# Decoder layer: gated recurrence and two expert-routed feed-forward stages

A Trainium2 kernel in raw Bass, and a series of changes to it. Each change is traced through the code, then its result is given.

The kernel programs the five engines directly and orders them by counted semaphores. Four batches of 512 tokens first pass through a normalised, gated scan and an output projection. Meanwhile ACT squares the sixteen expert matrices through the four slots of `raw`, which lie on bytes that `ctxw` takes over in batches 2 and 3. The rows are then gathered into 19 blocks by token id, passed through one of four experts in the pipelined `step2` of PE, ACT, DVE and GpSimd, and routed to the top two of eight experts for `step3`. During `step2`, SP loads expert matrices 0 to 11 into `stage`, ACT writes their scaled high halves into `wm` and DVE the remainders, with `w_hi` and `w_lo` handing the buffer back.

## The inputs

The reference program's inputs, by name, type and shape:

~~~text
x: float32 [4, 512, 512]
itok_BxS_13_99985: int32 [4, 512]
ctx_2048: float32 [4, 512, 512]
L0_attn_Wi: float32 [512, 512]
L0_attn_Wf: float32 [512, 512]
L0_attn_Wg: float32 [512, 512]
L0_attn_g_norm_weight: float32 [512]
L0_attn_Wo: float32 [512, 512]
L0_ffn_gate_w: float32 [512, 8]
L0_ffn_fc1_w: float32 [8, 512, 512]
L0_ffn_fc1_b: float32 [8, 512]
L0_ffn_fc2_w: float32 [8, 512, 512]
L0_ffn_fc2_b: float32 [8, 512]
L0_ffn_alpha: float32 [8]
~~~

## The kernel

This version passes the check below. Parts that the changes do not touch are left out, as marked.

~~~python
import concourse.bass as bass
from concourse import mybir
from contextlib import ExitStack
P = 128
D = 512
C = D // P
BATCH, SEQ = 4, 512
TOK = BATCH * SEQ
ROWS = TOK + P
TB = SEQ // P
T16 = TOK // P
E2, E3, TOPK = 4, 8, 2
NB2 = (TOK + E2 * (P - 1)) // P
NB3 = (TOK * TOPK + E3 * (P - 1)) // P
GROUP = 8
GROUPS = -(-TOPK * NB2 // GROUP)
PER_EXPERT = 25000 // E2
EPS = 1e-5
FIT = 14
SHARE_SCALE = 2.0 ** 14
X_SCALE = 16.0
def decoder_layer(nc, x, tid, ctxT, wiT, wfT, wgT, gnorm, woT, gate_w, expert_w, fc1_b, fc2_b, alpha, out):
    f32, f32r, bf16, f16, i32 = (mybir.dt.float32, mybir.dt.float32r, mybir.dt.bfloat16,
                                 mybir.dt.float16, mybir.dt.int32)
    ALU = mybir.AluOpType
    ACT = mybir.ActivationFunctionType
    AX = mybir.AxisListType
    ds = bass.ds
    BASE = 16512
    REG_C, REG_A, REG_B = BASE, BASE + 65536, BASE + 2 * 65536
    REG_D, END = BASE + 3 * 65536, 229344
    top = {}
    def at(region, name, shape, dt):
        size = 4
        for n in shape[1:]:
            size *= n
        if dt in (bf16, f16):
            size //= 2
        off = top.get(region, region[0])
        t = nc.alloc_sbuf_tensor_at(name, shape, dt, offset=off)
        top[region] = off + (size + 31) // 32 * 32
        assert top[region] <= region[1], (name, top[region], region)
        return t
# ... lines 44 to 97 left out
    undo_i = at(d, "scales_undone_i", [P, 3], i32)
    wscale = at(d, "scale_of_matrix", [P, 2 * E3], f32)
    undo = at(d, "undo", [P, 2], f32)
    b1t = at(d, "fc1_bias_tile", [P, E3 * D // P], f32)
    c1 = (REG_C, REG_A, "ctx")
    ctxw = at(c1, "ctx_w", [P, E2, 2, C, D], f32r)
    craw = (REG_C + 32768, REG_A, "raw")
    raw = at(craw, "attn_raw", [P, 4, C, D], f32)
    attw = at((REG_A, REG_B, "attn"), "attn_w", [P, 4, 2, C, D], f32r)
    wm = at((REG_A, REG_D, "experts"), "expert_w", [P, 2 * E3, 2, C, D], f16)
    b1 = (REG_B, REG_D, "attn_act")
    xn = at(b1, "x_norm", [P, TB, D], f32)
    xT = at(b1, "x_norm_T", [P, 2, C, SEQ], f32r)
    oT = at(b1, "mixed_T", [P, 2, C, SEQ], f32r)
    XRES = top[b1]
    xres = at(b1, "x_residual", [P, TB, D], f32)
    gate, keep, sig_i, inp, state, sig_o, gsq, mixed = (
        at(b1, n, [P, SEQ], f32) for n in
        ("gate", "one_minus_gate", "sigmoid_i", "scan_input", "scan_state", "sigmoid_o", "g_squared", "mixed"))
    onehot2 = nc.alloc_sbuf_tensor_at("onehot_rows2", [P, T16, P], f16, offset=XRES)
    after2 = nc.alloc_sbuf_tensor_at("block_masks2", [P, NB2, E2 - 1], f32, offset=XRES + 6144)
    onehotb2 = nc.alloc_sbuf_tensor_at("onehot_blocks2", [P, T16, NB2], f16, offset=XRES + 2 * T16 * P)
    b2 = (REG_B + 32768, REG_D, "ctx_act")
    x1g = at(b2, "x1_rows", [P, 4, D], f32)
    x2n = at(b2, "x1_norm", [P, D], f32)
    x2T = at(b2, "x1_norm_T", [P, 2, C, P], f32r)
    sil = at(b2, "silu_z", [P, D], f32)
    hh = at(b2, "hidden2", [P, D], f32)
    hT = at(b2, "hidden2_T", [P, 2, C, P], f32r)
    x2b = at(b2, "x2_rows", [P, 2, D], f32)
    x3b = at(b2, "x2_norm", [P, 2, D], f32)
# ... lines 129 to 161 left out
    bank = [nc.alloc_psum_tensor(f"bank{n}", [P, 512], f32) for n in range(8)]
# ... lines 163 to 165 left out
    x1_rows = nc.dram_tensor("x1_rows_dram", [ROWS, D], f32, kind="Internal").ap()
    x3_rows = nc.dram_tensor("x3_rows_dram", [ROWS, D], f32, kind="Internal").ap()
    ctx = ExitStack()
    with ctx:
        def sem(name):
            return ctx.enter_context(nc.semaphore(name))
        def wait(eng, s, value):
            if not (isinstance(value, int) and value <= 0):
                eng.wait_ge(s, value)
# ... lines 175 to 196 left out
        x1g_in = [sem(f"x1g_in{n}") for n in range(4)]
        stats2 = sem("stats2"); mean2 = sem("mean2"); var2 = sem("var2"); rstd2 = sem("rstd2"); x2n_done = sem("x2n_done")
        xt2_done = sem("xt2_done"); x2T_hi = sem("x2T_hi"); x2T_lo = sem("x2T_lo")
        z2_done = sem("z2_done"); sil_done = sem("sil_done"); h2_done = sem("h2_done")
        ht2_done = sem("ht2_done"); hT_hi = sem("hT_hi"); hT_lo = sem("hT_lo")
        y2_done = sem("y2_done"); x2_done = sem("x2_done"); stats3 = sem("stats3"); mean3 = sem("mean3")
        var3 = sem("var3"); rstd3_done = sem("rstd3_done"); x3_done = sem("x3_done")
        t3_done = sem("t3_done"); x3T_done = sem("x3T_done"); lg_done = sem("lg_done")
        x2_stored = sem("x2_stored"); x3_stored = sem("x3_stored")
        bias_in = sem("bias_in"); bias_tile_in = sem("bias_tile_in")
        pre_in = [sem(f"pre_in{n}") for n in range(4)]
        measured = sem("measured"); sums_done = sem("sums_done"); sums_spread = sem("sums_spread")
        bounds_done = sem("bounds_done"); roots_done = sem("roots_done"); scales_done = sem("scales_done")
        wraw_in = sem("wraw_in"); w_hi = sem("w_hi"); w_lo = sem("w_lo")
        raw13_in = sem("raw13_in"); raw14_in = sem("raw14_in"); raw15_in = sem("raw15_in")
        w_scaled = sem("w_scaled"); w_lo_pool = sem("w_lo_pool")
        root3_done = sem("root3_done")
        xg_in = [sem(f"xg_in{n}") for n in range(4)]
        idx3_set = sem("idx3_set"); idx3_out_set = sem("idx3_out_set")
        xt3_done = sem("xt3_done"); xgT_hi = sem("xgT_hi"); xgT_lo = sem("xgT_lo"); z3_done = sem("z3_done"); hb_done = sem("hb_done")
        hg_done = sem("hg_done"); ht3_done = sem("ht3_done"); hgT_hi = sem("hgT_hi"); hgT_lo = sem("hgT_lo"); y3_done = sem("y3_done")
        yb_done = sem("yb_done"); yw_done = sem("yw_done"); added = sem("added")
        def one(ap):
            return ap.rearrange("p a n -> p (a n)")
        def one2(ap):
            return ap.rearrange("p a c n -> p (a c n)")
        def first(b):
            return isinstance(b, int) and b == 0
        h_scale = scale_i[:, 2:3].bitcast(f32)
        block = ctx.enter_context(nc.Block())
        x_v = x.rearrange("(n p) d -> p n d", p=P)
        x1_v = x1_rows.rearrange("(n p) d -> p n d", p=P)
        def weights(w):
            return w.rearrange("(c p) n -> p c n", p=P)
        def matrix(m):
            return weights(expert_w[ds(m * D, D), :])
        @block.sync
        def _(sp):
# ... lines 235 to 244 left out
            for rows in (x1_rows, x3_rows, out):
                sp.dma_start(rows[TOK:ROWS, :], stage[:, 0, :]).then_inc(spare_done, 16)
            sp.wait_ge(spare_done, 48)
            def batch(b, last):
                if not first(b):
                    sp.wait_ge(ctx_hi, 4 * b)
                    sp.wait_ge(ctx_lo, 4 * b)
                sp.dma_start(stage[:, :, :], weights(ctxT[ds(b * D, D), :])).then_inc(ctx_in, 16)
                if not last:
                    sp.wait_ge(t_done, C * (b + 1))
                    sp.dma_start(xn[:, :, :], x_v[:, ds((b + 1) * TB, TB), :]).then_inc(x_in, 16)
                if not first(b):
                    stores(b - 1)
                    sp.wait_ge(x1_stored, 16 * TB * b)
                else:
                    sp.wait_ge(hot2_used, T16)
                    sp.wait_ge(eb2_done, 1)
                sp.dma_start(xres[:, :, :], x_v[:, ds(b * TB, TB), :]).then_inc(res_in, 16)
            def stores(b):
                for t in range(TB):
                    sp.wait_ge(x1_done, TB * b + t + 1)
                    sp.dma_start(x1_v[:, ds(b * TB + t, 1), :], xres[:, t:t + 1, :]).then_inc(x1_stored, 16)
            batch(0, False)
            with sp.Fori(1, BATCH - 1) as b:
                batch(b, False)
            batch(BATCH - 1, True)
            stores(BATCH - 1)
            sp.wait_ge(ctx_hi, C * E2)
            sp.wait_ge(ctx_lo, C * E2)
            sp.dma_start(stage[:, :, :], matrix(0)).then_inc(wraw_in, 16)
            with sp.Fori(1, 13) as m:
                sp.wait_ge(w_lo, m)
                sp.dma_start(stage[:, :, :], matrix(m)).then_inc(wraw_in, 16)
            sp.wait_ge(y2_done, NB2)
            sp.dma_start(raw13[:, :, :], matrix(13)).then_inc(raw13_in, 16)
            sp.wait_ge(x2_stored, 16 * NB2)
            sp.wait_ge(x3_stored, 16 * NB2)
            sp.dma_start(raw14[:, :, :], matrix(14)).then_inc(raw14_in, 16)
            sp.dma_start(bias1[:, :, :], fc1_b.partition_broadcast(P)).then_inc(bias_in, 16)
            sp.dma_start(bias2[:, :, :], fc2_b.partition_broadcast(P)).then_inc(bias_in, 16)
            sp.wait_ge(w_lo_pool, 1)
            sp.dma_start(stage[:, :, :], matrix(15)).then_inc(raw15_in, 16)
        @block.gpsimd
        def _(pool):
# ... lines 289 to 293 left out
            pool.memset(zero_n[:, :], 0.0).then_inc(filled, 1)
            pool.memset(stage[:, 0, :], 0.0).then_inc(zeroed, 1)
            pool.iota(iota[:, :], [[1, P]], base=0, channel_multiplier=0,
                      allow_small_or_imprecise_dtypes=True).then_inc(filled, 1)
# ... lines 298 to 306 left out
            def root1(b):
                pool.wait_ge(var1, b + 1)
                pool.tensor_tensor(rstd[:, :], veps[:, :], minus_half[:, :], ALU.pow).then_inc(rstd1, 1)
            def root_ms(b):
                pool.wait_ge(ms_done, b + 1)
                pool.tensor_tensor(rms[:, :], ms[:, :], minus_half[:, :], ALU.pow).then_inc(rms_done, 1)
# ... lines 313 to 319 left out
            def waited():
                pool.sem_inc(turns, 1)
            def rows(dst, k, table, j, done, count):
                pool.tensor_copy(dst[:, k:k + 1], table[:, ds(j, 1)]).then_inc(done, 1)
                pool.wait_ge(done, count)
            def gather2(j, k):
# ... lines 326 to 331 left out
            def root2(j):
                pool.wait_ge(var2, j + 1)
                pool.tensor_tensor(rstd[:, 0:1], veps[:, 0:1], minus_half[:, 0:1], ALU.pow).then_inc(rstd2, 1)
# ... lines 335 to 353 left out
            pool.wait_ge(row2_done, 1)
            pool.wait_ge(x1_stored, 16 * T16)
            gather2(0, 0)
            gather2(1, 1)
# ... lines 358 to 362 left out
            def step2(j, k):
                static = isinstance(j, int)
                if not static or j + 2 < NB2:
                    root2(j + 2)
                if not static or j + 3 < NB2:
                    gather2(j + 3, (k + 3) % 4)
                if not static or 1 <= j <= NB2:
                    scatter_x2(j - 1, (k - 1) % 4)
                    root3(j - 1)
                if not static or j >= 2:
                    scatter_x3(j - 2, (k - 2) % 4)
# ... lines 374 to 380 left out
            def low_of_scaled(m, scaled, n):
                pool.wait_ge(w_scaled, n + 1)
                pool.tensor_tensor(one2(wm[:, m:m + 1, 1, :, :]), scaled[:, :, :].rearrange("p c n -> p (c n)"),
                                   one2(wm[:, m:m + 1, 0, :, :]), ALU.subtract).then_inc(w_lo_pool, 1)
            low_of_scaled(12, stage, 0)
            low_of_scaled(13, raw13, 1)
# ... lines 387 to 421 left out
        def _(pe):
            pe.wait_ge(consts, 2)
            def three(dst, lhs_hi, lhs_lo, rhs, n, last):
                pe.matmul(dst, lhs_lo, rhs[0], start=(n == 0), stop=False)
                pe.matmul(dst, lhs_hi, rhs[0], start=False, stop=False)
                return pe.matmul(dst, lhs_hi, rhs[1], start=False, stop=last)
# ... lines 428 to 439 left out
            def units(b):
                pe.wait_ge(xT_hi, C * (b + 1))
                pe.wait_ge(xT_lo, C * (b + 1))
                for e in range(C):
                    u = C * b + e
                    if first(b) and e == 0:
                        pe.wait_ge(raw_lo, 1)
                    wait(pe, keep_done, u)
                    wait(pe, gate_done, u)
                    project(ps_f, 0, e).then_inc(f_done, 1)
                    if first(b) and e == 0:
                        pe.wait_ge(raw_lo, 2)
                    wait(pe, isig_done, u)
                    project(ps_i, 1, e).then_inc(i_done, 1)
                    if e > 0:
                        square_sums(u - 1, e - 1)
                    if first(b) and e == 0:
                        pe.wait_ge(raw_lo, 3)
                    wait(pe, gsq_done, u)
                    project(ps_g, 2, e).then_inc(g_done, 1)
                    if first(b) and e == 1:
                        pe.wait_ge(hot2, 1)
                        for t in range(T16):
                            pe.matmul(ps_route[:, 0:NB2], onehot2[:, t, :], onehotb2[:, t, :],
                                      start=(t == 0), stop=(t == T16 - 1)).then_inc(hot2_used, 1)
            def turn_x(b, c):
                n = C * b + c
# ... lines 467 to 472 left out
            def out_project(b, t):
                n = TB * b + t
                pe.wait_ge(oT_hi, C * (b + 1))
                pe.wait_ge(oT_lo, C * (b + 1))
                if t >= 2:
                    wait(pe, x1_done, n - 1)
# ... lines 479 to 483 left out
            def between(b):
                turn_x(b, 0)
                square_sums(C * b - 1, C - 1)
                turn_x(b, 1)
                out_project(b - 1, 0)
                turn_x(b, 2)
                out_project(b - 1, 1)
                turn_x(b, 3)
                out_project(b - 1, 2)
                out_project(b - 1, 3)
            def ranks(masks, n, done):
                pe.matmul(ps_route[:, 0:n], before[:, :], masks, start=True, stop=True)
                pe.matmul(ps_route[:, n:2 * n], ones_b[:, :], masks, start=True, stop=True).then_inc(done, 1)
# ... lines 497 to 519 left out
            def expert_of(table, table_done, j, n):
                pe.wait_ge(table_done, 1)
                return pe.value_load(table[0:1, ds(j, 1)], min_val=0, max_val=n - 1)
            def turn4(dst, src, done):
                for c in range(C):
                    last = pe.transpose(dst[:, c * P:(c + 1) * P], src[:, c * P:(c + 1) * P], ident[:, :])
                last.then_inc(done, 1)
            def turn_in2(j):
                pe.wait_ge(x2n_done, j + 1)
                wait(pe, x2T_lo, j)
                wait(pe, x2T_hi, j)
                turn4(ps_xt, x2n, xt2_done)
            def step2(j, k):
                static = isinstance(j, int)
                if not static or j < NB2:
                    exp_in = expert_of(eb2, eb2_done, j, E2)
                    pe.wait_ge(x2T_lo, j + 1)
                    pe.wait_ge(x2T_hi, j + 1)
                    wait(pe, h2_done, j)
                    expert2(ps_h, x2T, exp_in).then_inc(z2_done, 1)
                if not static or j + 1 < NB2:
                    turn_in2(j + 1)
                if not static or 3 <= j:
                    pe.wait_ge(x3T_done, j - 2)
                    for c in range(C):
                        last = pe.matmul(ps_lg[:, ds((j - 3) * E3, E3)], x3T[:, c, :], gatew[:, c, :],
                                         start=(c == 0), stop=(c == C - 1))
                    last.then_inc(lg_done, 1)
                if not static or 1 <= j <= NB2:
                    exp_out = expert_of(eb2, eb2_done, j - 1, E2)
                    pe.wait_ge(hT_lo, j)
                    pe.wait_ge(hT_hi, j)
                    wait(pe, x2_done, j - 1)
                    expert2(ps_o, hT, exp_out).then_inc(y2_done, 1)
                if not static or j < NB2:
                    pe.wait_ge(h2_done, j + 1)
                    wait(pe, hT_lo, j)
                    wait(pe, hT_hi, j)
                    turn4(ps_ht, hh, ht2_done)
                if not static or 2 <= j < NB2 + 2:
                    pe.wait_ge(x3_done, j - 1)
                    wait(pe, x3T_done, j - 2)
                    turn4(ps_x3t, x3b[:, k % 2, :], t3_done)
# ... lines 563 to 591 left out
            def step3(j, k):
                static = isinstance(j, int)
                if not static or j < NB3:
# ... lines 595 to 597 left out
                    if static and j == 0:
                        pe.wait_ge(w_lo, E3)
                    expert3(ps_h, xgT, 0, exp_in).then_inc(z3_done, 1)
                if not static or j + 1 < NB3:
# ... lines 602 to 605 left out
                if not static or 1 <= j:
# ... lines 607 to 609 left out
                    if static and j == 1:
                        pe.wait_ge(w_lo, 2 * E3 - 2)
                        pe.wait_ge(w_lo_pool, 2)
                    expert3(ps_o, hgT, E3, exp_out).then_inc(y3_done, 1)
# ... lines 614 to 626 left out
        def _(act):
# ... lines 628 to 634 left out
            def load_matrix(m):
                act.dma_start(raw[:, m % 4, :, :], matrix(m)).then_inc(pre_in[m % 4], 16)
            def measure(m):
                act.wait_ge(pre_in[m % 4], 16 * (m // 4 + 1))
                act.activation(raw[:, m % 4, :, :], raw[:, m % 4, :, :], ACT.Square,
                               accum_out=sqs[:, m:m + 1]).then_inc(measured, 1)
                if m + 4 < 2 * E3:
                    act.wait_ge(measured, m + 1)
                    load_matrix(m + 4)
            def units(b):
                for e in range(C):
                    u = C * b + e
                    act.wait_ge(f_done, u + 1)
                    wait(act, state_done, u)
                    act.activation(gate[:, :], ps_f[:, :], ACT.Sigmoid).then_inc(gate_done, 1)
                    wait(act, inp_done, u)
                    act.activation(keep[:, :], ps_f[:, :], ACT.Sigmoid, scale=-1.0).then_inc(keep_done, 1)
                    if e == 0:
                        act.wait_ge(ctx_in, 16 * (b + 1))
                    act.wait_ge(i_done, u + 1)
                    wait(act, isig_done, u)
                    act.activation(sig_i[:, :], ps_i[:, :], ACT.Sigmoid).then_inc(sigi_done, 1)
                    act.activation(one(ctxw[:, ds(b, 1), 0, e, :]), stage[:, e, :], ACT.Copy).then_inc(ctx_hi, 1)
                    if isinstance(b, int) and u in MEASURES:
                        measure(MEASURES[u][0])
                    act.wait_ge(state_done, u + 1)
                    wait(act, go_done, u)
                    act.activation(sig_o[:, :], state[:, :], ACT.Sigmoid).then_inc(sigo_done, 1)
                    act.wait_ge(mixed_done, u + 1)
                    wait(act, y_done, TB * b)
                    act.activation(oT[:, 0, e, :], mixed[:, :], ACT.Copy).then_inc(oT_hi, 1)
                    wait(act, ss_done, u)
                    act.activation(gsq[:, :], ps_g[:, :], ACT.Square).then_inc(gsq_done, 1)
                    if first(b) and e == 0:
                        act.wait_ge(raw_lo, 4)
                        for m in range(4):
                            load_matrix(m)
                    if isinstance(b, int) and u in MEASURES:
                        measure(MEASURES[u][1])
            def between(b):
                for c in range(C):
                    act.wait_ge(t_done, C * b + c + 1)
                    act.wait_ge(g_done, C * b)
                    act.activation(xT[:, 0, c, :], ps_t[c % 2][:, :], ACT.Copy).then_inc(xT_hi, 1)
            MEASURES = {1: (0, 1), 2: (2, 3), 3: (4, 5), 4: (9, 10), 5: (11, 12), 6: (13, 14)}
            units(0)
            between(1)
            for m in (6, 7, 8):
                measure(m)
            units(1)
            measure(15)
            act.wait_ge(bias_tile_in, 16)
            act.activation(b1t[:, :], b1t[:, :], ACT.Square, accum_out=sqs[:, 2 * E3:2 * E3 + 1]).then_inc(measured, 1)
            with act.Fori(2, BATCH) as b:
                between(b)
                units(b)
            def step2(j, k, split):
                static = isinstance(j, int)
                if not static or j < NB2:
                    act.wait_ge(z2_done, j + 1)
                    wait(act, h2_done, j)
                    act.activation(sil[:, :], ps_h[:, :], ACT.Silu).then_inc(sil_done, 1)
                if not static or j + 1 < NB2:
                    turn_in2(j + 1)
                if not static or 2 <= j:
                    act.wait_ge(rstd3_done, j - 1)
                    act.wait_ge(x2_done, j - 1)
                    wait(act, x3_stored, 16 * (j - 3) if not static or j > 3 else 0)
                    wait(act, t3_done, j - 3)
                    act.activation(x3b[:, k % 2, :], x2b[:, k % 2, :], ACT.Identity, bias=shift3[:, :],
                                   scale=rstd3[:, :]).then_inc(x3_done, 1)
                if not static or j < NB2:
                    act.wait_ge(ht2_done, j + 1)
                    wait(act, y2_done, j)
                    act.activation(hT[:, 0, :, :].rearrange("p c q -> p (c q)"), ps_ht[:, :], ACT.Copy).then_inc(hT_hi, 1)
                if split is not None:
                    act.wait_ge(wraw_in, 16 * (split + 1))
                    act.wait_ge(scales_done, 1)
                    act.activation(one2(wm[:, ds(split, 1), 0, :, :]), stage[:, :, :].rearrange("p c n -> p (c n)"),
                                   ACT.Copy, scale=wscale[:, ds(split, 1)]).then_inc(w_hi, 1)
                if not static or j >= 2:
                    act.wait_ge(t3_done, j - 1)
                    wait(act, lg_done, j - 2)
                    act.activation(x3T[:, :, :].rearrange("p c q -> p (c q)"), ps_x3t[:, :], ACT.Copy).then_inc(x3T_done, 1)
            def turn_in2(j):
                act.wait_ge(xt2_done, j + 1)
                wait(act, z2_done, j)
                act.activation(x2T[:, 0, :, :].rearrange("p c q -> p (c q)"), ps_xt[:, :], ACT.Copy).then_inc(x2T_hi, 1)
            turn_in2(0)
            def scaled_high(m, raw_m, raw_m_in):
                act.wait_ge(raw_m_in[0], raw_m_in[1])
                act.activation(wm[:, m, 0, :, :], raw_m[:, :, :], ACT.Copy, scale=wscale[:, m:m + 1]).then_inc(w_hi, 1)
                act.wait_ge(w_hi, m + 1)
                act.activation(raw_m[:, :, :], raw_m[:, :, :], ACT.Copy, scale=wscale[:, m:m + 1]).then_inc(w_scaled, 1)
            for j in range(4):
                step2(j, j, None)
            with act.Fori(4, 16, 4) as j:
                for k in range(4):
                    step2(j + k, k, j + k - 4)
            for j in range(16, NB2 + 1):
                step2(j, j % 4, None)
            act.wait_ge(x2_done, NB2)
            scaled_high(12, stage, (wraw_in, 16 * 13))
            step2(NB2 + 1, (NB2 + 1) % 4, None)
            act.wait_ge(lg_ready, 1)
            act.activation(pr[:, :, :], t8[:, :, :], ACT.Exp).then_inc(exp_done, 1)
            scaled_high(13, raw13, (raw13_in, 16))
            act.wait_ge(hot3_used, TOPK * NB2)
            act.wait_ge(raw14_in, 16)
            act.activation(wm[:, 14, 0, :, :], raw14[:, :, :], ACT.Copy, scale=wscale[:, 14:15]).then_inc(w_hi, 1)
            act.wait_ge(raw15_in, 16)
            act.activation(wm[:, 15, 0, :, :], stage[:, :, :], ACT.Copy, scale=wscale[:, 15:16]).then_inc(w_hi, 1)
            act.wait_ge(w_lo, 13)
            def turn_in3(j):
                act.wait_ge(xt3_done, j + 1)
                wait(act, z3_done, j)
                act.activation(xgT[:, 0, :], ps_xt[:, :], ACT.Copy, scale=X_SCALE).then_inc(xgT_hi, 1)
            def step3(j):
                static = isinstance(j, int)
                if not static or j < NB3:
                    act.wait_ge(hb_done, j + 1)
# ... lines 756 to 759 left out
                if not static or j < NB3:
                    act.wait_ge(ht3_done, j + 1)
                    wait(act, y3_done, j)
                    act.activation(hgT[:, 0, :], ps_ht[:, :], ACT.Copy, scale=h_scale).then_inc(hgT_hi, 1)
            turn_in3(0)
            step3(0)
# ... lines 766 to 769 left out
        def _(dve):
            steps = [0]
            def link(ins):
                steps[0] += 1
                ins.then_inc(chain, 1)
                dve.wait_ge(chain, steps[0])
            def stats(b):
                for t in range(TB):
                    dve.bn_stats(bn[:, t, :], xn[:, t, :]).then_inc(stats1, 1)
            def means():
                for t in range(TB):
                    dve.bn_aggr(mv[:, t, :], bn[:, t, :]).then_inc(mean1, 1)
            def add_eps(b):
                dve.wait_ge(mean1, TB * (b + 1))
                dve.tensor_scalar(veps[:, :], mv[:, :, 1], EPS, None, ALU.add).then_inc(var1, 1)
            def norm(b):
                dve.wait_ge(rstd1, b + 1)
                for t in range(TB):
                    dve.tensor_scalar(xn[:, t, :], xn[:, t, :], mv[:, t, 0:1], rstd[:, t:t + 1],
                                      ALU.subtract, ALU.mult).then_inc(x_normed, 1)
            def low_x(b, c):
                dve.wait_ge(xT_hi, C * b + c + 1)
                dve.tensor_tensor(xT[:, 1, c, :], ps_t[c % 2][:, :], xT[:, 0, c, :].bitcast(f32),
                                  ALU.subtract).then_inc(xT_lo, 1)
            def low_raw(n):
                dve.wait_ge(raw_hi, n + 1)
                dve.tensor_tensor(attw[:, n, 1, :, :], raw[:, n, :, :], attw[:, n, 0, :, :].bitcast(f32),
                                  ALU.subtract).then_inc(raw_lo, 1)
            def units(b, last):
                for e in range(C):
                    u = C * b + e
                    dve.wait_ge(sigi_done, u + 1)
                    dve.tensor_tensor(inp[:, :], ps_i[:, :], sig_i[:, :], ALU.mult).then_inc(isig_done, 1)
                    dve.wait_ge(isig_done, u + 1)
                    if e == 1 and not last:
                        dve.wait_ge(stats1, TB * (b + 2))
                    dve.wait_ge(keep_done, u + 1)
                    dve.tensor_tensor(inp[:, :], inp[:, :], keep[:, :], ALU.mult).then_inc(inp_done, 1)
                    if e == 1 and not last:
                        means()
                    dve.wait_ge(inp_done, u + 1)
                    dve.wait_ge(gate_done, u + 1)
                    wait(dve, sigo_done, u)
                    wait(dve, go_done, u)
                    dve.tensor_tensor_scan(state[:, :], gate[:, :], inp[:, :], 0.0, ALU.mult, ALU.add).then_inc(state_done, 1)
                    dve.wait_ge(ctx_hi, u + 1)
                    dve.tensor_tensor(one(ctxw[:, ds(b, 1), 1, e, :]), stage[:, e, :],
                                      one(ctxw[:, ds(b, 1), 0, e, :]).bitcast(f32), ALU.subtract).then_inc(ctx_lo, 1)
                    dve.wait_ge(sigo_done, u + 1)
                    dve.scalar_tensor_tensor(state[:, :], state[:, :], gn[:, e:e + 1], sig_o[:, :],
                                             ALU.mult, ALU.mult).then_inc(go_done, 1)
                    dve.wait_ge(go_done, u + 1)
                    dve.wait_ge(g_done, u + 1)
                    wait(dve, oT_lo, u)
                    wait(dve, oT_hi, u)
                    dve.tensor_tensor(mixed[:, :], ps_g[:, :], state[:, :], ALU.mult).then_inc(mixed_done, 1)
                    dve.wait_ge(oT_hi, u + 1)
                    dve.tensor_tensor(oT[:, 1, e, :], mixed[:, :], oT[:, 0, e, :].bitcast(f32),
                                      ALU.subtract).then_inc(oT_lo, 1)
                    if first(b) and e == 0:
                        low_raw(3)
                        onehots2()
                    if first(b) and e == 2:
                        token_rows2()
                    if not last:
                        if e == 0:
                            dve.wait_ge(x_in, 16 * (b + 2))
                            stats(b + 1)
                        if e == 1:
                            add_eps(b + 1)
                        if e == 2:
                            norm(b + 1)
            def mean_square(b):
                dve.wait_ge(ss_done, C * (b + 1))
                dve.tensor_scalar(ms[:, :], ps_ss[:, 0:TB], 1.0 / D, EPS, ALU.mult, ALU.add).then_inc(ms_done, 1)
# ... lines 845 to 852 left out
            def between(b):
                low_x(b, 0)
                mean_square(b - 1)
                low_x(b, 1)
                residual(b - 1, 0)
                low_x(b, 2)
                residual(b - 1, 1)
                low_x(b, 3)
                residual(b - 1, 2)
                residual(b - 1, 3)
# ... lines 863 to 892 left out
            def rows_of(tokv, row, pad, n):
                link(dve.tensor_scalar(pad[:, 0:n], tokv, 0.0, spare_row[:, 0:1], ALU.is_equal, ALU.mult))
                return dve.scalar_tensor_tensor(row, tokv, -1.0, pad[:, 0:n], ALU.add, ALU.add)
# ... lines 896 to 933 left out
            def token_rows2():
                dve.wait_ge(hot2_used, T16)
                link(dve.tensor_copy(tokv2[:, :], ps_route[:, 0:NB2]))
                rows_of(tokv2[:, :], row2[:, 0:NB2], pad2, NB2).then_inc(row2_done, 1)
# ... lines 938 to 967 left out
            def x1_stats(j, k):
                dve.wait_ge(x1g_in[k], 4 * (j - k) + 16)
                dve.bn_stats(bn[:, 0, :], x1g[:, k, :]).then_inc(stats2, 1)
            def x1_mean():
                dve.bn_aggr(mv[:, 0, :], bn[:, 0, :]).then_inc(mean2, 1)
            def x1_var(j):
                wait(dve, rstd2, j)
                dve.wait_ge(mean2, j + 1)
                dve.tensor_scalar(veps[:, 0:1], mv[:, 0, 1:2], EPS, None, ALU.add).then_inc(var2, 1)
            def x1_norm(j, k):
                dve.wait_ge(rstd2, j + 1)
                wait(dve, xt2_done, j)
                dve.tensor_scalar(x2n[:, :], x1g[:, k, :], mv[:, 0, 0:1], rstd[:, 0:1],
                                  ALU.subtract, ALU.mult).then_inc(x2n_done, 1)
            def low_x2(j):
                dve.wait_ge(x2T_hi, j + 1)
                flat = "p c q -> p (c q)"
                dve.tensor_tensor(x2T[:, 1, :, :].rearrange(flat), ps_xt[:, :],
                                  x2T[:, 0, :, :].bitcast(f32).rearrange(flat), ALU.subtract).then_inc(x2T_lo, 1)
            def low_weights(m):
                dve.wait_ge(w_hi, m + 1)
                dve.scalar_tensor_tensor(one2(wm[:, ds(m, 1), 1, :, :]), stage[:, :, :].rearrange("p c n -> p (c n)"),
                                         wscale[:, ds(m, 1)], one2(wm[:, ds(m, 1), 0, :, :]),
                                         ALU.mult, ALU.subtract).then_inc(w_lo, 1)
            def step2(j, k, split=None):
                static = isinstance(j, int)
                k1, k2 = (k + 2) % 4, (k - 1) % 4
                kk = k2 % 2
                flat = "p c q -> p (c q)"
                if not static or j < NB2:
                    dve.wait_ge(sil_done, j + 1)
                    wait(dve, ht2_done, j)
                    dve.tensor_tensor(hh[:, :], ps_h[:, :], sil[:, :], ALU.mult).then_inc(h2_done, 1)
                ahead = not static or j + 2 < NB2
                if split is not None:
                    low_weights(split)
                if ahead:
                    x1_stats(j + 2, k1)
                if not static or j + 1 < NB2:
                    if ahead:
                        dve.wait_ge(stats2, j + 3)
                    low_x2(j + 1)
                if ahead:
                    x1_mean()
                    x1_var(j + 2)
                if not static or 1 <= j <= NB2:
                    dve.wait_ge(y2_done, j)
                    wait(dve, x2_stored, 16 * (j - 2) if not static or j > 2 else 0)
                    wait(dve, x3_done, j - 2)
                    dve.tensor_tensor(x2b[:, kk, :], ps_o[:, :], x1g[:, k2, :], ALU.add).then_inc(x2_done, 1)
                if ahead:
                    x1_norm(j + 2, k1)
                if not static or 1 <= j <= NB2:
                    dve.wait_ge(x2_done, j)
                    dve.bn_stats(bn3[:, :], x2b[:, kk, :]).then_inc(stats3, 1)
                if not static or j < NB2:
                    if not static:
                        dve.wait_ge(stats3, j)
                        dve.wait_ge(rstd3_done, j - 1)
                    dve.wait_ge(hT_hi, j + 1)
                    dve.tensor_tensor(hT[:, 1, :, :].rearrange(flat), ps_ht[:, :],
                                      hT[:, 0, :, :].bitcast(f32).rearrange(flat), ALU.subtract).then_inc(hT_lo, 1)
                if not static or 1 <= j <= NB2:
                    if static:
                        dve.wait_ge(stats3, j)
                        wait(dve, rstd3_done, j - 1)
                    dve.bn_aggr(mv3[:, :], bn3[:, :]).then_inc(mean3, 1)
                    dve.wait_ge(mean3, j)
                    dve.tensor_scalar(minus_mean3[:, :], mv3[:, 0:1], -1.0, None, ALU.mult)
                    dve.tensor_scalar(veps3[:, :], mv3[:, 1:2], EPS, None, ALU.add).then_inc(var3, 1)
            for j in range(2):
                x1_stats(j, j)
                dve.wait_ge(stats2, j + 1)
                x1_mean()
                x1_var(j)
                if j == 1:
                    low_x2(0)
                x1_norm(j, j)
            for j in range(5):
                step2(j, j % 4)
            with dve.Fori(5, 17, 4) as j:
                for k in range(4):
                    step2(j + k, (k + 1) % 4, j + k - 5)
# ... lines 1051 to 1053 left out
            def wide(v):
                return v.unsqueeze(2).broadcast_to([P, NB2, E3])
# ... lines 1056 to 1060 left out
            link(dve.tensor_reduce(red[:, 0, :], lg[:, :, :], AX.X, ALU.max))
            dve.tensor_tensor(t8[:, :, :], lg[:, :, :], wide(red[:, 0, :]), ALU.subtract).then_inc(lg_ready, 1)
            dve.wait_ge(lg_ready, 1)
            link(dve.tensor_copy(lg[:, :, :], iota[:, 0:E3].unsqueeze(1).broadcast_to([P, NB2, E3])))
            dve.wait_ge(exp_done, 1)
            link(dve.tensor_reduce(red[:, 1, :], pr[:, :, :], AX.X, ALU.add))
            link(dve.reciprocal(red[:, 2, :], red[:, 1, :]))
            link(dve.tensor_tensor(pr[:, :, :], pr[:, :, :], wide(red[:, 2, :]), ALU.mult))
            def largest(mask, score):
                link(dve.tensor_reduce(score, pr[:, :, :], AX.X, ALU.max))
                link(dve.tensor_tensor(t8[:, :, :], pr[:, :, :], wide(score), ALU.is_lt))
                link(dve.scalar_tensor_tensor(t8[:, :, :].rearrange(f3), t8[:, :, :].rearrange(f3), float(E3),
                                              lg[:, :, :].rearrange(f3), ALU.mult, ALU.add))
                link(dve.tensor_reduce(red[:, 3, :], t8[:, :, :], AX.X, ALU.min))
                link(dve.tensor_tensor(mask, lg[:, :, :], wide(red[:, 3, :]), ALU.is_equal))
            largest(mm[:, 0, :, :], red[:, 4, :])
            link(dve.scalar_tensor_tensor(pr[:, :, :].rearrange(f3), mm[:, 0, :, :].rearrange(f3), -2.0,
                                          pr[:, :, :].rearrange(f3), ALU.mult, ALU.add))
            largest(mm[:, 1, :, :], red[:, 5, :])
            both = mm[:, :, :, :].rearrange("p k t e -> p (k t) e")
            link(dve.tensor_tensor(both, both, real[:, :, :].rearrange("p k t -> p (k t)").unsqueeze(2)
                                   .broadcast_to([P, TOPK * NB2, E3]), ALU.mult))
            dve.tensor_tensor(mb[:, :, :].rearrange("p e t -> p t e"), mm[:, 0, :, :], mm[:, 1, :, :],
                              ALU.add).then_inc(mask3_done, 1)
            dve.wait_ge(rank3_done, 1)
            shares = [
                lambda: dve.tensor_tensor(red[:, 6, :], red[:, 4, :], red[:, 5, :], ALU.add),
                lambda: dve.reciprocal(red[:, 6, :], red[:, 6, :]),
                lambda: dve.tensor_tensor(red[:, 4:6, :], red[:, 4:6, :], real[:, :, :], ALU.mult),
                lambda: dve.scalar_tensor_tensor(share[:, :].rearrange("p (k t) -> p k t", k=TOPK), red[:, 4:6, :],
                                                 SHARE_SCALE, red[:, 6, :].unsqueeze(1).broadcast_to([P, TOPK, NB2]),
                                                 ALU.mult, ALU.mult),
                lambda: dve.tensor_copy(val3[:, :, 1], share[:, :]),
                lambda: dve.tensor_tensor(val3[:, :, 2], share[:, :], val3[:, :, 1], ALU.subtract),
            ]
            place(E3, NB2, cum3, rank3, shares)
            for k in range(TOPK):
                last = dve.tensor_tensor(t8r[:, k, :, :], rank3[:, :, :].rearrange("p e t -> p t e"),
# ... lines 1099 to 1140 left out
            def expert_of(j):
                dve.wait_ge(eb3_done, 1)
                return dve.value_load(eb3[0:1, ds(j, 1)], min_val=0, max_val=E3 - 1)
            def low_last(m, raw_m):
                dve.wait_ge(w_hi, m + 1)
                dve.scalar_tensor_tensor(wm[:, m, 1, :, :], raw_m[:, :, :], wscale[:, m:m + 1], wm[:, m, 0, :, :],
                                         ALU.mult, ALU.subtract).then_inc(w_lo, 1)
            def low_x3(j):
                dve.wait_ge(xgT_hi, j + 1)
                dve.scalar_tensor_tensor(xgT[:, 1, :], ps_xt[:, :], X_SCALE, xgT[:, 0, :],
                                         ALU.mult, ALU.subtract).then_inc(xgT_lo, 1)
            def step3(j, k):
                static = isinstance(j, int)
# ... lines 1154 to 1164 left out
                if not static or j >= 1:
# ... lines 1166 to 1170 left out
                    dve.wait_ge(yb_done, j)
                    dve.tensor_scalar(yb[:, k1, :], yb[:, k1, :], w3[:, ds(j - 1, 1)], None, ALU.mult).then_inc(yw_done, 1)
                if not static or j < NB3:
                    dve.wait_ge(hgT_hi, j + 1)
                    dve.scalar_tensor_tensor(hgT[:, 1, :], ps_ht[:, :], h_scale, hgT[:, 0, :],
                                             ALU.mult, ALU.subtract).then_inc(hgT_lo, 1)
            low_last(14, raw14)
            low_x3(0)
# ... lines 1179 to 1186 left out
_INS = ["x", "tid", "ctxT", "wiT", "wfT", "wgT", "gnorm", "woT", "gate_w", "expert_w", "fc1_b", "fc2_b", "alpha"]
def kernel(**inputs):
# ... lines 1189 to 1204 left out
    for name in _INS:
        a = np.ascontiguousarray(laid[name])
        arrays[f"in_{name}"] = a
        args.append(nc.dram_tensor(f"in_{name}", a.shape, mybir.dt.from_np(a.dtype), kind="ExternalInput").ap())
    out = nc.dram_tensor("out_rows", (ROWS, D), mybir.dt.float32, kind="ExternalOutput").ap()
# ... lines 1210 to 1213 left out
~~~

## The check

Each version is built for the chip and then run in the instruction-level simulator with its race detector on. The run must end, and the outputs must be finite and agree with the reference within bounds. A version can fail by a data race (a PSUM bank conflict among them), a semaphore race, a deadlock, NaN or inf, wrong values, a read of memory that it has not written, or a refusal by the build. The simulator fills memory that was never written with NaN and refuses most reads of bytes that still belong to an earlier tile.

## Change 1, to the kernel above

~~~diff
--- before.py
+++ after.py
@@ -669,8 +669,9 @@
                         act.wait_ge(raw_lo, 4)
                         for m in range(4):
                             load_matrix(m)
-                    if isinstance(b, int) and u in MEASURES:
-                        measure(MEASURES[u][1])
+                        measure(0)
+                    if isinstance(b, int):
+                        measure(2 * u + 1)
             def between(b):
                 for c in range(C):
                     act.wait_ge(t_done, C * b + c + 1)
~~~

The change has `units` call `measure(0)` after the first four `load_matrix` calls and `measure(2 * u + 1)` at the end of every static unit, leaving the other `measure` calls unaltered. Two things are to be checked: whether the `measured` count reaches m + 1 only after matrix m has been squared, and whether each `measure(m)` finds matrix m in `raw[:, m % 4]` with no load in flight there.

`measure(m)` adds 1 to `measured` on every call, whichever matrix it squares, and lets `load_matrix(m + 4)` go once the count is m+1. `MEASURES` still gives 0 as first entry of unit 1 and 2 as first entry of unit 2. ACT's order is therefore 0, 1 at the end of unit 0, then 0 again and 3 in unit 1, then 2. The third increment belongs to the repeated call, so the count reaches 3 before matrix 2 is squared.

The first `measure(0)` brings `measured` to 1 and issues `load_matrix(4)` into `raw[:, 0]`, which takes `pre_in[0]` from 16 to 32. In unit 1, `measure(MEASURES[u][0])` is `measure(0)` once more. Its wait is for 16, a count that the load of matrix 0 already supplied, and no ACT line before it waits for 32. The Square reads `raw[:, 0]` with the DMA of matrix 4 unordered against it. This read precedes every reload that the wrong count would release, so the data race starts here.

Verdict: it fails with a data race.

Result: the version failed with a data race.

~~~text
RaceCondition: Single-core race (core 0)
READ(attn_raw_107) without proper synchronization with prior op WRITE(attn_raw_107) that updates pre_in0 to 32, but this READ only waited on pre_in0 >= 16. The prior op is SDMA packets on HWDGE queue of Activation (qActDynamicHW) engines 0,1,2,3,4,5,6,7,8,9,10,11,12,13,14,15 (#4 on engine 0).
Prior Instruction I-5372 : ACT DMACopy wait:S[measured]>=1 out=[dt.float32@attn_raw_107_set:[[8192, 128], [512, 4], [1, 512]]] in=[dt.float32@in_expert_w_set+1048576:[[512, 128], [65536, 4], [1, 512]]] queue=qActDynamicHW mode=Copy oob_is_err=True cce_op=AluOpType.bypass single_packet=False ant_dge_precooked=True  update:S[pre_in0]+=16
[cut]
~~~

## Change 2, to the kernel above

~~~diff
--- before.py
+++ after.py
@@ -655,8 +655,8 @@
                     wait(act, isig_done, u)
                     act.activation(sig_i[:, :], ps_i[:, :], ACT.Sigmoid).then_inc(sigi_done, 1)
                     act.activation(one(ctxw[:, ds(b, 1), 0, e, :]), stage[:, e, :], ACT.Copy).then_inc(ctx_hi, 1)
-                    if isinstance(b, int) and u in MEASURES:
-                        measure(MEASURES[u][0])
+                    if isinstance(b, int) and u > 0:
+                        measure(2 * u)
                     act.wait_ge(state_done, u + 1)
                     wait(act, go_done, u)
                     act.activation(sig_o[:, :], state[:, :], ACT.Sigmoid).then_inc(sigo_done, 1)
@@ -669,20 +669,17 @@
                         act.wait_ge(raw_lo, 4)
                         for m in range(4):
                             load_matrix(m)
-                    if isinstance(b, int) and u in MEASURES:
-                        measure(MEASURES[u][1])
+                        measure(0)
+                    if isinstance(b, int):
+                        measure(2 * u + 1)
             def between(b):
                 for c in range(C):
                     act.wait_ge(t_done, C * b + c + 1)
                     act.wait_ge(g_done, C * b)
                     act.activation(xT[:, 0, c, :], ps_t[c % 2][:, :], ACT.Copy).then_inc(xT_hi, 1)
-            MEASURES = {1: (0, 1), 2: (2, 3), 3: (4, 5), 4: (9, 10), 5: (11, 12), 6: (13, 14)}
             units(0)
             between(1)
-            for m in (6, 7, 8):
-                measure(m)
             units(1)
-            measure(15)
             act.wait_ge(bias_tile_in, 16)
             act.activation(b1t[:, :], b1t[:, :], ACT.Square, accum_out=sqs[:, 2 * E3:2 * E3 + 1]).then_inc(measured, 1)
             with act.Fori(2, BATCH) as b:
~~~

The change drops `MEASURES` and spreads all `measure` calls over the units of the first two batches, two per unit. Two things are to be checked: whether the calls take each of the sixteen matrices exactly once, in the order `pre_in` and `measured` assume, and whether every load into `raw` and read of it is over before `ctxw` is written on the same bytes.

Of ACT's `units` calls, only `units(0)` and `units(1)` pass an int `b`, so static units run from u = 0 to 7. Unit 0 issues loads 0 to 3 and calls `measure(0)` and `measure(1)`; each later unit calls `measure(2 * u)`, then `measure(2 * u + 1)`. That is 0 to 15, once each and in order. So `measured` at m+1 means matrix m is squared, which releases `load_matrix(m + 4)`, and `pre_in[m % 4]` at 16 * (m // 4 + 1) is the full count of matrix m's own load.

`ctxw` has 16384 bytes per expert, and `raw` starts at `REG_C + 32768`, so it lies on `ctxw[:, 2]` and `ctxw[:, 3]`. Of `ctxw`, units 0 to 7 write only `ctxw[:, 0]` and `ctxw[:, 1]`. The last load, 15, leaves `measure(11)`; `measure(12)` to `measure(15)` wait for 64 on each `pre_in`. ACT's unit 8 write follows its wait for `f_done` at 9, which PE raises only after its wait for `xT_hi` at 12, a count that ACT's `between(2)` gives after `measure(15)`. DVE writes after `ctx_hi` at u+1. Both places hold.

Verdict: it passes the check.

Result: the version passed the check.

## Change 3, on top of change 2

~~~diff
--- before.py
+++ after.py
@@ -677,9 +677,13 @@
                     act.wait_ge(t_done, C * b + c + 1)
                     act.wait_ge(g_done, C * b)
                     act.activation(xT[:, 0, c, :], ps_t[c % 2][:, :], ACT.Copy).then_inc(xT_hi, 1)
+            MEASURES = {1: (0, 1), 2: (2, 3), 3: (4, 5), 4: (9, 10), 5: (11, 12), 6: (13, 14)}
             units(0)
             between(1)
+            for m in (6, 7, 8):
+                measure(m)
             units(1)
+            measure(15)
             act.wait_ge(bias_tile_in, 16)
             act.activation(b1t[:, :], b1t[:, :], ACT.Square, accum_out=sqs[:, 2 * E3:2 * E3 + 1]).then_inc(measured, 1)
             with act.Fori(2, BATCH) as b:
@@ -1083,7 +1087,6 @@
             shares = [
                 lambda: dve.tensor_tensor(red[:, 6, :], red[:, 4, :], red[:, 5, :], ALU.add),
                 lambda: dve.reciprocal(red[:, 6, :], red[:, 6, :]),
-                lambda: dve.tensor_tensor(red[:, 4:6, :], red[:, 4:6, :], real[:, :, :], ALU.mult),
                 lambda: dve.scalar_tensor_tensor(share[:, :].rearrange("p (k t) -> p k t", k=TOPK), red[:, 4:6, :],
                                                  SHARE_SCALE, red[:, 6, :].unsqueeze(1).broadcast_to([P, TOPK, NB2]),
                                                  ALU.mult, ALU.mult),
~~~

The change restores the `MEASURES` table and the `measure` calls for 6, 7, 8 and 15 outside `units`, and removes the multiplication of `red[:, 4:6, :]` by `real` from `shares`. Two things are to be checked: whether shares of rows that `real` marks as padding stay out of the result, and whether each `measure(m)` reads `raw[:, m % 4]` while it holds matrix m unsquared.

The line that multiplies `both` by `real` still clears both expert masks of a padding row. Without the removed line, `red[:, 4:6, :]` keeps such a row's two probabilities, so `share` and `val3[:, :, 1]` are no longer cleared there. These DVE lines stand behind `dve.wait_ge(exp_done, 1)`, and ACT raises `exp_done` only after all its batches. Execution meets the second place long before.

In the version it starts from, `units(0)` already makes the calls 0 to 7. In unit 3, `measure(6)` brings `measured` to 7 and issues `load_matrix(10)` into `raw[:, 2]`, which takes `pre_in[2]` from 32 to 48. After `between(1)` the restored loop calls `measure(6)` again. Its wait is for 16 * (6 // 4 + 1) = 32, met since matrix 6 landed, and no ACT line has waited for 48. The Square reads `raw[:, 2]`, already squared once, with the DMA of matrix 10 unordered against it. That is a data race.

Verdict: it fails with a data race.

Result: the version failed with a data race.

~~~text
RaceCondition: Single-core race (core 0)
READ(attn_raw_107) without proper synchronization with prior op WRITE(attn_raw_107) that updates pre_in2 to 48, but this READ only waited on pre_in2 >= 32. The prior op is SDMA packets on HWDGE queue of Activation (qActDynamicHW) engines 0,1,2,3,4,5,6,7,8,9,10,11,12,13,14,15 (#10 on engine 0).
Prior Instruction I-5437 : ACT DMACopy wait:S[measured]>=7 out=[dt.float32@attn_raw_107_set+4096:[[8192, 128], [512, 4], [1, 512]]] in=[dt.float32@in_expert_w_set+2621440:[[512, 128], [65536, 4], [1, 512]]] queue=qActDynamicHW mode=Copy oob_is_err=True cce_op=AluOpType.bypass single_packet=False ant_dge_precooked=True  update:S[pre_in2]+=16
[cut]
~~~

## Change 4, to the kernel above

This one passes the check and is taken as given; later changes start from it.

~~~diff
--- before.py
+++ after.py
@@ -104,6 +104,7 @@
     craw = (REG_C + 32768, REG_A, "raw")
     raw = at(craw, "attn_raw", [P, 4, C, D], f32)
     attw = at((REG_A, REG_B, "attn"), "attn_w", [P, 4, 2, C, D], f32r)
+    raw_even = nc.alloc_sbuf_tensor_at("raw_even", [P, C, D], f32, offset=REG_A + 11 * 8192)
     wm = at((REG_A, REG_D, "experts"), "expert_w", [P, 2 * E3, 2, C, D], f16)
     b1 = (REG_B, REG_D, "attn_act")
     xn = at(b1, "x_norm", [P, TB, D], f32)
~~~

## Change 5, on top of change 4

~~~diff
--- before.py
+++ after.py
@@ -208,7 +208,7 @@
         pre_in = [sem(f"pre_in{n}") for n in range(4)]
         measured = sem("measured"); sums_done = sem("sums_done"); sums_spread = sem("sums_spread")
         bounds_done = sem("bounds_done"); roots_done = sem("roots_done"); scales_done = sem("scales_done")
-        wraw_in = sem("wraw_in"); w_hi = sem("w_hi"); w_lo = sem("w_lo")
+        wraw_in = [sem("even_raw_in"), sem("odd_raw_in")]; raw12_in = sem("raw12_in"); w_hi = sem("w_hi"); w_lo = sem("w_lo")
         raw13_in = sem("raw13_in"); raw14_in = sem("raw14_in"); raw15_in = sem("raw15_in")
         w_scaled = sem("w_scaled"); w_lo_pool = sem("w_lo_pool")
         root3_done = sem("root3_done")
@@ -223,6 +223,7 @@
             return ap.rearrange("p a c n -> p (a c n)")
         def first(b):
             return isinstance(b, int) and b == 0
+        raw_of = (raw_even, stage)
         h_scale = scale_i[:, 2:3].bitcast(f32)
         block = ctx.enter_context(nc.Block())
         x_v = x.rearrange("(n p) d -> p n d", p=P)
@@ -272,10 +273,18 @@
             stores(BATCH - 1)
             sp.wait_ge(ctx_hi, C * E2)
             sp.wait_ge(ctx_lo, C * E2)
-            sp.dma_start(stage[:, :, :], matrix(0)).then_inc(wraw_in, 16)
-            with sp.Fori(1, 13) as m:
+            sp.dma_start(stage[:, :, :], matrix(1)).then_inc(wraw_in[1], 16)
+            sp.wait_ge(x1_stored, 16 * T16)
+            sp.wait_ge(mixed_done, C * BATCH)
+            sp.wait_ge(oT_lo, C * BATCH)
+            sp.dma_start(raw_even[:, :, :], matrix(0)).then_inc(wraw_in[0], 16)
+            with sp.Fori(2, 12, 2) as m:
+                sp.wait_ge(w_lo, m - 1)
+                sp.dma_start(raw_even[:, :, :], matrix(m)).then_inc(wraw_in[0], 16)
                 sp.wait_ge(w_lo, m)
-                sp.dma_start(stage[:, :, :], matrix(m)).then_inc(wraw_in, 16)
+                sp.dma_start(stage[:, :, :], matrix(m + 1)).then_inc(wraw_in[1], 16)
+            sp.wait_ge(w_lo, 12)
+            sp.dma_start(stage[:, :, :], matrix(12)).then_inc(raw12_in, 16)
             sp.wait_ge(y2_done, NB2)
             sp.dma_start(raw13[:, :, :], matrix(13)).then_inc(raw13_in, 16)
             sp.wait_ge(x2_stored, 16 * NB2)
@@ -709,9 +718,11 @@
                     wait(act, y2_done, j)
                     act.activation(hT[:, 0, :, :].rearrange("p c q -> p (c q)"), ps_ht[:, :], ACT.Copy).then_inc(hT_hi, 1)
                 if split is not None:
-                    act.wait_ge(wraw_in, 16 * (split + 1))
+                    act.wait_ge(wraw_in[k % 2], 8 * (split - k % 2) + 16)
                     act.wait_ge(scales_done, 1)
-                    act.activation(one2(wm[:, ds(split, 1), 0, :, :]), stage[:, :, :].rearrange("p c n -> p (c n)"),
+                    if k == 3:
+                        act.wait_ge(w_lo, split)
+                    act.activation(one2(wm[:, ds(split, 1), 0, :, :]), raw_of[k % 2][:, :, :].rearrange("p c n -> p (c n)"),
                                    ACT.Copy, scale=wscale[:, ds(split, 1)]).then_inc(w_hi, 1)
                 if not static or j >= 2:
                     act.wait_ge(t3_done, j - 1)
@@ -735,7 +746,7 @@
             for j in range(16, NB2 + 1):
                 step2(j, j % 4, None)
             act.wait_ge(x2_done, NB2)
-            scaled_high(12, stage, (wraw_in, 16 * 13))
+            scaled_high(12, stage, (raw12_in, 16))
             step2(NB2 + 1, (NB2 + 1) % 4, None)
             act.wait_ge(lg_ready, 1)
             act.activation(pr[:, :, :], t8[:, :, :], ACT.Exp).then_inc(exp_done, 1)
@@ -985,9 +996,9 @@
                 flat = "p c q -> p (c q)"
                 dve.tensor_tensor(x2T[:, 1, :, :].rearrange(flat), ps_xt[:, :],
                                   x2T[:, 0, :, :].bitcast(f32).rearrange(flat), ALU.subtract).then_inc(x2T_lo, 1)
-            def low_weights(m):
+            def low_weights(m, parity):
                 dve.wait_ge(w_hi, m + 1)
-                dve.scalar_tensor_tensor(one2(wm[:, ds(m, 1), 1, :, :]), stage[:, :, :].rearrange("p c n -> p (c n)"),
+                dve.scalar_tensor_tensor(one2(wm[:, ds(m, 1), 1, :, :]), raw_of[parity][:, :, :].rearrange("p c n -> p (c n)"),
                                          wscale[:, ds(m, 1)], one2(wm[:, ds(m, 1), 0, :, :]),
                                          ALU.mult, ALU.subtract).then_inc(w_lo, 1)
             def step2(j, k, split=None):
@@ -1000,34 +1011,36 @@
                     wait(dve, ht2_done, j)
                     dve.tensor_tensor(hh[:, :], ps_h[:, :], sil[:, :], ALU.mult).then_inc(h2_done, 1)
                 ahead = not static or j + 2 < NB2
+                if not static or j + 1 < NB2:
+                    low_x2(j + 1)
                 if split is not None:
-                    low_weights(split)
+                    low_weights(split, (k + 1) % 2)
                 if ahead:
                     x1_stats(j + 2, k1)
-                if not static or j + 1 < NB2:
-                    if ahead:
-                        dve.wait_ge(stats2, j + 3)
-                    low_x2(j + 1)
-                if ahead:
-                    x1_mean()
-                    x1_var(j + 2)
                 if not static or 1 <= j <= NB2:
                     dve.wait_ge(y2_done, j)
                     wait(dve, x2_stored, 16 * (j - 2) if not static or j > 2 else 0)
                     wait(dve, x3_done, j - 2)
+                    if ahead:
+                        dve.wait_ge(stats2, j + 3)
                     dve.tensor_tensor(x2b[:, kk, :], ps_o[:, :], x1g[:, k2, :], ALU.add).then_inc(x2_done, 1)
+                elif ahead:
+                    dve.wait_ge(stats2, j + 3)
                 if ahead:
-                    x1_norm(j + 2, k1)
+                    x1_mean()
+                    x1_var(j + 2)
+                if not static or j < NB2:
+                    dve.wait_ge(hT_hi, j + 1)
+                    dve.tensor_tensor(hT[:, 1, :, :].rearrange(flat), ps_ht[:, :],
+                                      hT[:, 0, :, :].bitcast(f32).rearrange(flat), ALU.subtract).then_inc(hT_lo, 1)
                 if not static or 1 <= j <= NB2:
                     dve.wait_ge(x2_done, j)
                     dve.bn_stats(bn3[:, :], x2b[:, kk, :]).then_inc(stats3, 1)
-                if not static or j < NB2:
+                if ahead:
                     if not static:
                         dve.wait_ge(stats3, j)
                         dve.wait_ge(rstd3_done, j - 1)
-                    dve.wait_ge(hT_hi, j + 1)
-                    dve.tensor_tensor(hT[:, 1, :, :].rearrange(flat), ps_ht[:, :],
-                                      hT[:, 0, :, :].bitcast(f32).rearrange(flat), ALU.subtract).then_inc(hT_lo, 1)
+                    x1_norm(j + 2, k1)
                 if not static or 1 <= j <= NB2:
                     if static:
                         dve.wait_ge(stats3, j)
~~~

The change stages even-numbered expert matrices below 12 in `raw_even` and odd ones in `stage`, with a semaphore for each, and reorders the vector engine's `step2`. Two things are to be checked: whether the reordered waits in `step2` keep every producer ahead of its consumer without a cycle between engines, and whether accesses to `raw_even` are ordered against those to `oT` and `wm[:, 11]` on the same bytes.

`low_x2(j + 1)` needs `x2T_hi` at j+2, which goes back to the `x1_norm` of step j-1. `stats2` at j+3 is awaited on both branches before `x1_mean`. `y2_done` at j needs `hT_lo` at j, from step j-1; `hT_hi` at j+1 needs `h2_done` at j+1, the step's first increment; `x1_norm` needs `rstd2` at j+3, fed by the `var2` above it. ACT's `act.wait_ge(w_lo, split)` asks for j-4, which DVE's step j gives after `sil_done` and `x2T_hi`, both earlier in that ACT step. Each of these waits rests on an earlier line or step.

`raw_even` is 8192 bytes at `REG_B` + 24576, exactly `oT[:, 0]` and `wm[:, 11]`. SP's first load waits for `oT_lo` at 16, past ACT's writes and DVE's reads, and for `x1_stored` at 256, past sixteen `x1_done`, one per `out_project` tile. Later loads wait for `w_lo` at m-1, so matrix m-2 is spent. With `split` 11, `k` is 3: `wm[:, 11, 0]` is written after `w_lo` reaches 11, when matrix 10 has been read, and `wm[:, 11, 1]` after `w_hi` reaches 12.

Verdict: it passes the check.

Result: the version passed the check.
